# A change to a kernel

A Trainium2 kernel in Tile for eight cores. Each change is traced through the code before it is run; then its result is given, and at the end why.

## The inputs

From the reference program:

~~~python
kernel_name = 'mk_cond_resid_d2_seqx_r2_6e4bb0'
_drawn_inputs = setup_float32
def setup_float32(seed: int=0):
    np.random.seed(seed)
    _w = jnp.asarray
    def _rec_inputs():
        import jax
        import jax.numpy as jnp
        _rk = jax.random.key(0)
        x = -1.528e-05 + 0.9999 * jax.random.normal(jax.random.fold_in(_rk, 1), (128, 128, 512), jnp.float32)
        _lenS = 128 - jax.random.randint(jax.random.fold_in(_rk, 7), (128,), 0, max(1, 128 // 4) + 1, jnp.int32)
        _lenS2 = 128 - jax.random.randint(jax.random.fold_in(_rk, 8), (128,), 0, max(1, 128 // 4) + 1, jnp.int32)
        cond_1024 = -0.00608245 + 1.00131 * jax.random.normal(jax.random.fold_in(_rk, 11), (128, 512), jnp.float32)
        return (x, cond_1024)
    x, cond_1024 = _rec_inputs()
    def _L0_cond_setup():
        import jax, jax.numpy as jnp
        import numpy as np
        LATENT = 512
        key = jax.random.key(0)
        k1, k2, k3, k4 = jax.random.split(key, 4)
        B, T, D = (64, 256, LATENT)
        h_t = jax.random.normal(k1, (B, D), dtype=jnp.float32)
        z = jax.random.normal(k2, (B, T, D), dtype=jnp.float32)
        bound = 1.0 / np.sqrt(2 * D)
        W = jax.random.uniform(k3, (D, 2 * D), minval=-bound, maxval=bound, dtype=jnp.float32)
        b = jax.random.uniform(k4, (D,), minval=-bound, maxval=bound, dtype=jnp.float32)
        alpha = jnp.full((D,), 0.1, dtype=jnp.float32)
        return {'h_t': h_t, 'z': z, 'W': W, 'b': b, 'alpha': alpha}
    _L0_cond_all = _L0_cond_setup()
    _L0_cond_in = {k: v for k, v in _L0_cond_all.items() if k in ('W', 'b', 'alpha')}
    del _L0_cond_all
    def _L1_cond_setup():
        import jax, jax.numpy as jnp
        import numpy as np
        N, T, D, H = (64, 256, 512, 512)
        key = jax.random.key(0)
        k1, k2, k3, k4 = jax.random.split(key, 4)
        x = jax.random.normal(k1, (N, T, D), dtype=jnp.float32)
        h0 = jax.random.normal(k2, (N, H), dtype=jnp.float32)
        Wx = jax.random.normal(k3, (D, H), dtype=jnp.float32) / jnp.sqrt(jnp.float32(D))
        Wh = jax.random.normal(k4, (H, H), dtype=jnp.float32) / jnp.sqrt(jnp.float32(H))
        b = jnp.zeros((H,), dtype=jnp.float32)
        return {'x': x, 'h0': h0, 'Wx': Wx, 'Wh': Wh, 'b': b}
    _L1_cond_all = _L1_cond_setup()
    _L1_cond_in = {k: v for k, v in _L1_cond_all.items() if k in ('Wx', 'Wh', 'b')}
    del _L1_cond_all
    return {'x': x, 'cond_1024': cond_1024, 'L0_cond_W': _L0_cond_in['W'], 'L0_cond_b': _L0_cond_in['b'], 'L0_cond_alpha': _L0_cond_in['alpha'], 'L1_cond_Wx': _L1_cond_in['Wx'], 'L1_cond_Wh': _L1_cond_in['Wh'], 'L1_cond_b': _L1_cond_in['b']}
def setup_float32(seed=0):
    import zlib
    import numpy as np
    out = dict(_drawn_inputs(seed))
    spreads = {'L0_cond_alpha': (0.10000000149011612, 0.6), 'L1_cond_b': (0.0, 0.1)}
    factors = {'L0_cond_b': 26.719}
    for name, (base, spread) in spreads.items():
        noise = np.random.default_rng([zlib.crc32(name.encode()), seed]).standard_normal(out[name].shape)
        drawn = base * np.exp(spread * noise) if base else spread * noise
        out[name] = jnp.asarray(drawn.astype(out[name].dtype))
    for name, factor in factors.items():
        out[name] = (out[name] * factor).astype(out[name].dtype)
    return out
def setup_inputs():
    return {k: jnp.asarray(v).astype(jnp.bfloat16) for k, v in setup_float32(0).items()}
~~~

## The kernel

This version passes the check below.

~~~python
from concourse import bass, mybir
F32 = mybir.dt.float32
BF = mybir.dt.bfloat16
ACTF = mybir.ActivationFunctionType
ALU = mybir.AluOpType
ENG = mybir.EngineType
T = 128
NB = 16
D = 512
B = 16
LAG = 5
def input_shard_spec():
    return {
        "x": (("core_a", "core_b", "hbm"), None, None),
        "cond_1024": (("core_a", "core_b", "hbm"), None),
    }
def kernel(tc, ins, outs):
    nc = tc.nc
    out = outs[0]
    x = ins["x"]
    pe, act, dve, pool, sp = nc.tensor, nc.scalar, nc.vector, nc.gpsimd, nc.sync
    pid = nc.sync.partition_id()
    is0 = pid == 0
    from contextlib import ExitStack
    es = ExitStack()
    with es:
        cst = es.enter_context(tc.tile_pool(name="cst", bufs=1))
        recvp = es.enter_context(tc.tile_pool(name="recvp", bufs=1))
        ring = es.enter_context(tc.tile_pool(name="ring", bufs=1))
        psum = es.enter_context(tc.tile_pool(name="psum", bufs=1, space=bass.MemoryType.PSUM))
        ident = cst.tile([128, 128], BF, name="ident")
        wT = cst.tile([128, 8, 512], BF, name="wT")
        wx = cst.tile([128, 4, 512], BF, name="wx")
        wh = cst.tile([128, 4, 512], BF, name="wh")
        wnat = [cst.tile([128, 1024], BF, name=f"wnat{o}") for o in range(4)]
        zeros = cst.tile([128, 512], BF, name="zeros")
        condn = cst.tile([16, 512], BF, name="condn")
        small = cst.tile([12, 128], BF, name="small")
        cols = cst.tile([128, 12], F32, name="cols")
        leak = cst.tile([128, 4, 16], F32, name="leak")
        b1rep = cst.tile([128, 2, 4, 16], BF, name="b1rep")
        b0rep = cst.tile([128, 4, 8, 16], BF, name="b0rep")
        warm = cst.tile([128, 8], F32, name="warm")
        hinit = cst.tile([128, 4, 16], BF, name="hinit")
        GRP = ((0, 1), (1, 3), (3, 4))
        sg = [cst.tile([128, 16 * (b - a), 2], F32, name=f"sg{a}") for a, b in GRP]
        recv = [recvp.tile([128, 8, 512], BF, name=f"recv{j}") for j in range(NB)]
        def ptile(shape, dt, tag, bufs=1):
            return psum.tile(shape, dt, name=tag, tag=tag, bufs=bufs)
        def rtile(shape, dt, tag, bufs):
            return ring.tile(shape, dt, name=tag, tag=tag, bufs=bufs)
        u1 = ptile([128, 4, 8, 1, 16], F32, "u1")
        u2 = [ptile([128, 8, 2, 16], F32, f"u2{r}") for r in range(2)]
        u3 = ptile([128, 4, 8, 1, 16], F32, "u3")
        wbank = [ptile([128, 2, 4, 4, 16], F32, f"w{r}") for r in range(2)]
        def u_blk(g, j):
            if g == 1:
                return u2[j % 2]
            return (u1, u2, u3)[g][:, j % 4]
        def u_m(m, j):
            g, mm = ((0, 0), (1, 0), (1, 1), (2, 0))[m]
            return u_blk(g, j)[:, :, mm, :]
        xs_t = {}
        def load_x(j, eng=None):
            t = rtile([128, 512], BF, "xs", 4)
            (eng or sp).dma_start(out=t[:], in_=x[:, 8 * j:8 * j + 8, :].rearrange("b t d -> t b d"))
            xs_t[j] = t
        wf_t, w_t, xT_t, ZL_t, H0_t, X1_t, H1_t, YT_t, Y_t = ({} for _ in range(9))
        tt = ptile([128, 2, 4, 128], BF, "tt")
        def in_transpose(j, c):
            if c == 0:
                xT_t[j] = rtile([128, 4, 8, 16], BF, "xT", 4)
            pe.transpose(tt[:, 0, c, :], xs_t[j][:, 128 * c:128 * c + 128], ident[:])
        def in_evac(j, c, n=1):
            dve.tensor_copy(xT_t[j][:, c:c + n].rearrange("p c t b -> p c (t b)"), tt[:, 0, c:c + n, :])
        def zfill(j, c):
            if c == 0:
                ZL_t[j] = rtile([128, 8, 4, 16, 2], F32, "ZL", 3)
            pool.tensor_copy(ZL_t[j][:, :, c, :, 0], xT_t[j][:, c, :, :])
        def ubias(j, m, eng=None):
            (dve.tensor_copy if eng is None else eng.copy)(u_m(m, j), b0rep[:, m])
        def proj0(j, m, k):
            pe.matmul(u_m(m, j), wT[:, 4 + k, 128 * m:128 * m + 128], xT_t[j][:, k],
                      start=False, stop=False, skip_group_check=True)
        def wbias(q, h):
            if h == 0 and q not in w_t:
                wf_t[q] = wf_t[q % 2]
                w_t[q] = wf_t[q][:, 0]
            s = slice(2 * h, 2 * h + 2)
            dve.tensor_copy(w_t[q][:, s], b1rep[:])
        def proj1(q, m, k):
            j, h = divmod(q, 2)
            pe.matmul(w_t[q][:, :, m, :], wx[:, k, 128 * m:128 * m + 128],
                      X1_t[j][:, k, 4 * h:4 * h + 4, :],
                      start=False, stop=False, skip_group_check=True)
        def h0_prev(t, k):
            if t == 0:
                return hinit[:, k, :]
            j, i = divmod(t - 1, 8)
            return H0_t[j][:, k, i, :]
        def h1_prev(t, k):
            if t == 0:
                return hinit[:, k, :]
            j, i = divmod(t - 1, 8)
            return H1_t[j][:, k, i, :]
        def hl(t):
            j, i = divmod(t, 8)
            src = hinit[:] if t == 0 else H0_t[(t - 1) // 8][:, :, (t - 1) % 8, :]
            dve.tensor_tensor(ZL_t[j][:, i, :, :, 1], src, leak[:], ALU.mult)
        def mm0(t, k, m):
            j, i = divmod(t, 8)
            pe.matmul(u_m(m, j)[:, i, :], wT[:, k, 128 * m:128 * m + 128], h0_prev(t, k),
                      start=False, stop=False, skip_group_check=True)
        PH1 = [(0, 0), (0, 1), (0, 2), (0, 3)]
        PH2 = [(1, 0), (2, 0), (1, 1), (2, 1)]
        PH3 = [(3, 0), (3, 1), (1, 2), (2, 2), (3, 2), (1, 3), (2, 3), (3, 3)]
        v3 = None
        def l0_sig(t):
            j, i = divmod(t, 8)
            for g, (a, b) in enumerate(GRP):
                act.activation(sg[g][:, :, 1], u_blk(g, j)[:, i].rearrange("p c b -> p (c b)"), ACTF.Sigmoid)
        def l0_scan(t, vt):
            j, i = divmod(t, 8)
            for g, (a, b) in enumerate(GRP):
                dve.tensor_tensor_scan(vt[g][:].rearrange("p n w -> p (n w)"),
                                       sg[g][:].rearrange("p n w -> p (n w)"),
                                       ZL_t[j][:, i, a:b].rearrange("p c b w -> p (c b w)"),
                                       0.0, ALU.mult, ALU.add)
        def l0_tanh(t, vt):
            j, i = divmod(t, 8)
            if i == 0:
                H0_t[j] = rtile([128, 4, 8, 16], BF, "H0", 3)
            for g, (a, b) in enumerate(GRP):
                act.activation(H0_t[j][:, a:b, i, :], vt[g][:, :, 1].rearrange("p (c b) -> p c b", c=b - a), ACTF.Tanh)
        def x1add(a, b):
            j, i = divmod(a, 8)
            if i == 0:
                X1_t[j] = rtile([128, 4, 8, 16], BF, "X1", 4)
            s = slice(i, i + b - a)
            pool.tensor_tensor(X1_t[j][:, :, s, :], xT_t[j][:, :, s, :], H0_t[j][:, :, s, :], ALU.add)
        def mm1(t, m, k):
            q, i = divmod(t, 4)
            pe.matmul(w_t[q][:, i, m, :], wh[:, k, 128 * m:128 * m + 128], h1_prev(t, k),
                      start=False, stop=False, skip_group_check=True)
        def l1_act(t):
            q, i = divmod(t, 4)
            j, i8 = divmod(t, 8)
            if i8 == 0:
                H1_t[j] = rtile([128, 4, 8, 16], BF, "H1", 3)
            act.activation(H1_t[j][:, :, i8, :], w_t[q][:, i, :, :], ACTF.Tanh)
        def ysum(a, b):
            j, i = divmod(a, 8)
            if i == 0:
                YT_t[j] = rtile([128, 4, 8, 16], BF, "YT", 3)
            s = slice(i, i + b - a)
            pool.tensor_tensor(YT_t[j][:, :, s, :], X1_t[j][:, :, s, :], H1_t[j][:, :, s, :], ALU.add)
        def out_pe(j, c):
            if c == 0:
                Y_t[j] = rtile([128, 512], BF, "Y", 3)
            pe.transpose(tt[:, 1, c, :], YT_t[j][:, c].rearrange("p t b -> p (t b)"), ident[:])
        def out_evac(j, c):
            dve.tensor_copy(Y_t[j][:, 128 * c:128 * c + 128], tt[:, 1, c, :])
        cc = es.enter_context(tc.collective(replica_groups=[list(range(8))], shared_outs=[r[:] for r in recv], sems=NB))
        def send(j):
            inc = cc.remote_dma_broadcast_einops(recv[j][:], Y_t[j][:], remote_sem=cc.sems[j], repeat="R p f -> S p R f")
            cc.wait_inc(cc.sems[j], inc, acquire=[recv[j][:]])
        def store(j):
            for r in range(8):
                sp.dma_start(out=out[16 * r:16 * r + 16, 8 * j:8 * j + 8, :].rearrange("b t d -> t b d"),
                             in_=recv[j][:, r, :], cond=is0)
        def zero_bank(tile, n=1, w=512):
            for _ in range(n):
                pe.matmul(tile, zeros[:, 0:128], zeros[:, 0:w], start=True, stop=False, skip_group_check=True)
        W = ins["L0_cond_W"]
        with tc.manual_schedule(engines={ENG.PE, ENG.Activation, ENG.DVE, ENG.Pool}):
            sp.dma_start(out=wnat[0][:], in_=W[0:128, :])
            act.dma_start(out=wnat[1][:], in_=W[128:256, :])
            load_x(0)
            act.dma_start(out=wnat[2][:], in_=W[256:384, :])
            sp.dma_start(out=small[0:4, :], in_=ins["L0_cond_b"][:].rearrange("(c p) -> c p", c=4))
            act.dma_start(out=condn[:], in_=ins["cond_1024"][:, :])
            sp.dma_start(out=wnat[3][:], in_=W[384:512, :])
            dve.memset(zeros[:], 0.0)
            dve.memset(ident[:], 1.0)
            pool.affine_select(out=ident[:], in_=ident[:], pattern=[[-1, 128]], compare_op=ALU.is_equal,
                               fill=0.0, base=0, channel_multiplier=1)
            act.activation(warm[:], zeros[:, 0:8], ACTF.Sigmoid)
            sp.dma_start(out=small[4:8, :], in_=ins["L0_cond_alpha"][:].rearrange("(c p) -> c p", c=4))
            sp.dma_start(out=small[8:12, :], in_=ins["L1_cond_b"][:].rearrange("(c p) -> c p", c=4))
            load_x(1)
            sp.dma_start(out=wx[:], in_=ins["L1_cond_Wx"][:, :].rearrange("(k p) o -> p k o", p=128))
            load_x(2)
            sp.dma_start(out=wh[:], in_=ins["L1_cond_Wh"][:, :].rearrange("(k p) o -> p k o", p=128))
            for g in range(3):
                dve.memset(sg[g][:], 0.0)
            for u in (u1, u3):
                zero_bank(u[:].rearrange("p r t c b -> p (r t c b)"), 2)
            for u in u2:
                zero_bank(u[:].rearrange("p t c b -> p (t c b)"), 1, 256)
            def wtr(o, hf):
                n = 2 * o + 1 - hf
                pt = ptile([128, 2, 4, 128], BF, "v3") if n % 3 == 2 else \
                    wbank[n % 3][:].bitcast(BF).rearrange("p a t m b -> p (a t m b)").rearrange(
                        "p (a c n) -> p a c n", a=2, c=4)
                for kk in range(4):
                    pe.transpose(pt[:, 0, kk, :], wnat[o][:, 128 * (4 * hf + kk):128 * (4 * hf + kk) + 128], ident[:])
                (dve.tensor_copy if hf else act.copy)(wT[:, 4 * hf:4 * hf + 4, 128 * o:128 * o + 128], pt[:, 0])
            def pr(m):
                for k in range(4):
                    proj0(0, m, k)
            wtr(0, 1)
            wtr(0, 0)
            wtr(1, 1)
            for c in range(4):
                in_transpose(0, c)
            in_evac(0, 0, 4)
            for c in range(4):
                zfill(0, c)
            wtr(1, 0)
            pc = tt[:].rearrange("p a c n -> p a (c n)")
            for c in range(4):
                pe.transpose(pc[:, 1, 16 * c:16 * c + 16], condn[:, 128 * c:128 * c + 128], ident[:16, :16])
            pe.transpose(pc[:, 1, 64:76], small[:], ident[:12, :12])
            dve.tensor_copy(hinit[:].rearrange("p c b -> p (c b)"), pc[:, 1, 0:64])
            dve.tensor_copy(cols[:], pc[:, 1, 64:76])
            dve.tensor_copy(b0rep[:].rearrange("p m t b -> p m (t b)"), cols[:, 0:4].unsqueeze(2).to_broadcast([128, 4, 128]))
            for m in range(4):
                ubias(0, m, act)
            dve.tensor_scalar(leak[:], cols[:, 4:8].unsqueeze(2).to_broadcast([128, 4, 16]), -1.0, 1.0, ALU.mult, ALU.add)
            wtr(2, 1)
            wtr(2, 0)
            pr(0)
            pr(1)
            hl(0)
            wtr(3, 1)
            wtr(3, 0)
            pr(2)
            pr(3)
            dve.tensor_copy(b1rep[:], cols[:, 8:12].unsqueeze(1).unsqueeze(3).to_broadcast([128, 2, 4, 16]))
            for q in (0, 1):
                wf_t[q] = wbank[q]
                w_t[q] = wf_t[q][:, 0]
                zero_bank(wf_t[q][:].rearrange("p a t m b -> p (a t m b)"))
            for t in range(T + 24):
                j, i = divmod(t, 8)
                i4 = t % 4
                if i == 0 and j + 3 < NB:
                    load_x(j + 3)
                if i4 == 3 and t < T:
                    x1add(t - 3, t)
                late = [(0, 3)] if i == 7 else []
                ev = []
                if t < T:
                    for km in PH1:
                        if km not in late:
                            mm0(t, *km)
                c = i // 2
                if t < 2:
                    for cc_ in (2 * t, 2 * t + 1):
                        in_transpose(1, cc_)
                    ev.append(lambda t=t: in_evac(1, 2 * t, 2))
                elif j == 0 and i in (2, 3, 4, 5):
                    in_transpose(2, i - 2)
                    ev.append(lambda i=i: in_evac(2, i - 2))
                elif j > 0 and i % 2 == 0 and j + 2 < NB:
                    in_transpose(j + 2, c)
                    ev.append(lambda j=j, c=c: in_evac(j + 2, c))
                if i % 2 == 1 and j >= 2 and j - 2 < NB:
                    out_pe(j - 2, c)
                    ev.append(lambda j=j, c=c: out_evac(j - 2, c))
                if t < T:
                    for km in PH2 + PH3 + late:
                        mm0(t, *km)
                    v3 = ptile([128, 16, 2], F32, "v3")
                    vt = [rtile([128, 16, 2], F32, "v1", 1), rtile([128, 32, 2], F32, "v2", 1), v3]
                    l0_sig(t)
                    if j + 1 < NB and i in (1, 2, 5):
                        ubias(j + 1, (1, 2, 5).index(i), act)
                    l0_scan(t, vt)
                    l0_tanh(t, vt)
                    if j + 1 < NB and i == 6:
                        ubias(j + 1, 3, act)
                    if i4 in (2, 3):
                        wbias(t // 4, i4 - 2)
                    if t + 1 < T:
                        hl(t + 1)
                for e in ev:
                    e()
                if t > 0 and i4 == 0 and t <= T:
                    x1add(t - 1, t)
                la, lb = [], []
                s = t - LAG
                if 0 <= s < T:
                    la = [lambda m=m, k=k: mm1(s, m, k) for m in range(4) for k in range(4)]
                if i4 in (0, 1):
                    q = t // 4 - 1
                    if 0 <= q < T // 4:
                        lb = [lambda m=m, k=k: proj1(q, m, k) for m in (2 * i4, 2 * i4 + 1) for k in range(4)]
                elif j + 1 < NB:
                    m = (2, 3, 6, 7).index(i)
                    lb = [lambda k=k: proj0(j + 1, m, k) for k in range(4)]
                if t < 17:
                    need = (1600 if t < LAG else 1280) - 256 - 16 * len(la) - (64 if i4 in (0, 1) else 128) * len(lb)
                    need -= 256 if t < 2 else 128 if (t < 6 or t % 2 == 0) else 0
                    dz = wf_t[1 if t < LAG else (t - LAG) // 4][:, 1].rearrange("p t m b -> p (t m b)")
                    while need > 0:
                        n = min(need, 128)
                        lb.append(lambda n=n, dz=dz: pe.matmul(dz[:, 0:n], zeros[:, 0:128], zeros[:, 0:n], start=False, stop=False,
                                                        skip_group_check=True))
                        need -= n
                head = 8 if i4 == 0 else 9 if i == 2 else 13 if i == 7 else 0
                for f in la[:head]:
                    f()
                la = la[head:]
                na, nb = len(la), len(lb)
                ia = 0
                for ib in range(nb):
                    upto = (ib * na) // nb
                    for f in la[ia:upto]:
                        f()
                    ia = max(ia, upto)
                    lb[ib]()
                for f in la[ia:]:
                    f()
                if 0 <= s < T:
                    l1_act(s)
                if j + 1 < NB and i4 in (0, 2):
                    zfill(j + 1, i // 2)
                q = t // 4 - 2
                if 0 <= q < T // 4 and i4 in (1, 3):
                    a = 4 * q + (0 if i4 == 1 else 2)
                    ysum(a, a + 2)
                if i == 7 and j >= 2 and j - 2 < NB:
                    send(j - 2)
                    store(j - 2)
~~~

## The check

Each version is built for the chip and then run in the instruction-level simulator with its race detector on. The run must end, and the outputs must be finite and agree with the reference within bounds. A version can fail by a data race, a semaphore race, a deadlock, NaN or inf, wrong values, a read of memory that it has not written, or a refusal by the build. The simulator fills memory that was never written with NaN and refuses most reads of bytes that still belong to an earlier tile. Tile gives a tile its slot at its first write; tiles of one tag take their slots in the order in which the code first writes them, while other ready work may be reordered; a deadlock over slots is found when the kernel is built. The race detector takes semaphore waits and drains, with what follows from them, as order. Queue order serves between TensorE's matmuls and transposes, except in the row-tile case below; on another engine it does not order a compute instruction's write after an earlier compute instruction's read, whatever the distance. It also counts as data races, when nothing orders them, two engines on one PSUM bank and 32-partition quadrant, reads included; two matmuls from different row tiles of one tiling mode into one bank and quadrant; and two Pool instructions in which different Q7 cores both read or both write the same 16 partitions, the cores being counted from each operand's start partition. A wait on an engine's compute instruction covers its earlier compute instructions. Most reads of SBUF or PSUM bytes last written under another tensor's name are refused, padding included.

## Change 1, to the kernel above

~~~diff
--- before.py
+++ after.py
@@ -241,7 +241,8 @@
                 wf_t[q] = wbank[q]
                 w_t[q] = wf_t[q][:, 0]
                 zero_bank(wf_t[q][:].rearrange("p a t m b -> p (a t m b)"))
-            for t in range(T + 24):
+            hole, evac = [], []
+            for t in range(T + 25):
                 j, i = divmod(t, 8)
                 i4 = t % 4
                 if i == 0 and j + 3 < NB:
@@ -254,19 +255,23 @@
                     for km in PH1:
                         if km not in late:
                             mm0(t, *km)
+                for f in hole:
+                    f()
+                hole = []
                 c = i // 2
+                tr = []
                 if t < 2:
                     for cc_ in (2 * t, 2 * t + 1):
-                        in_transpose(1, cc_)
+                        tr.append(lambda cc_=cc_: in_transpose(1, cc_))
                     ev.append(lambda t=t: in_evac(1, 2 * t, 2))
                 elif j == 0 and i in (2, 3, 4, 5):
-                    in_transpose(2, i - 2)
+                    tr.append(lambda i=i: in_transpose(2, i - 2))
                     ev.append(lambda i=i: in_evac(2, i - 2))
                 elif j > 0 and i % 2 == 0 and j + 2 < NB:
-                    in_transpose(j + 2, c)
+                    tr.append(lambda j=j, c=c: in_transpose(j + 2, c))
                     ev.append(lambda j=j, c=c: in_evac(j + 2, c))
                 if i % 2 == 1 and j >= 2 and j - 2 < NB:
-                    out_pe(j - 2, c)
+                    tr.append(lambda j=j, c=c: out_pe(j - 2, c))
                     ev.append(lambda j=j, c=c: out_evac(j - 2, c))
                 if t < T:
                     for km in PH2 + PH3 + late:
@@ -284,8 +289,9 @@
                         wbias(t // 4, i4 - 2)
                     if t + 1 < T:
                         hl(t + 1)
-                for e in ev:
+                for e in evac:
                     e()
+                evac = ev
                 if t > 0 and i4 == 0 and t <= T:
                     x1add(t - 1, t)
                 la, lb = [], []
@@ -295,13 +301,22 @@
                 if i4 in (0, 1):
                     q = t // 4 - 1
                     if 0 <= q < T // 4:
-                        lb = [lambda m=m, k=k: proj1(q, m, k) for m in (2 * i4, 2 * i4 + 1) for k in range(4)]
-                elif j + 1 < NB:
-                    m = (2, 3, 6, 7).index(i)
-                    lb = [lambda k=k: proj0(j + 1, m, k) for k in range(4)]
+                        lb = [lambda q=q, n=n: proj1(q, n // 4, n % 4) for n in (range(0, 9) if i4 == 0 else range(9, 16))]
+                        if i4 == 0:
+                            hole, lb = lb[7:], lb[:7]
+                if j + 1 < NB and i4 > 0:
+                    m = (2, 3, 6, 7).index(i + (i4 == 1))
+                    pj = [lambda j=j, m=m, k=k: proj0(j + 1, m, k) for k in range(4)]
+                    if i4 == 1:
+                        hole = pj[:1]
+                    elif i4 == 2:
+                        lb, hole = pj[1:3], pj[3:]
+                    else:
+                        lb, hole = pj[:3], pj[3:]
                 if t < 17:
                     need = (1600 if t < LAG else 1280) - 256 - 16 * len(la) - (64 if i4 in (0, 1) else 128) * len(lb)
                     need -= 256 if t < 2 else 128 if (t < 6 or t % 2 == 0) else 0
+                    need -= 128
                     dz = wf_t[1 if t < LAG else (t - LAG) // 4][:, 1].rearrange("p t m b -> p (t m b)")
                     while need > 0:
                         n = min(need, 128)
@@ -320,16 +335,18 @@
                         f()
                     ia = max(ia, upto)
                     lb[ib]()
-                for f in la[ia:]:
+                for f in la[ia:] + tr:
                     f()
                 if 0 <= s < T:
                     l1_act(s)
-                if j + 1 < NB and i4 in (0, 2):
+                if j == 0 and i in (2, 3, 4, 5):
+                    zfill(1, i - 2)
+                if 0 < j < NB - 1 and i4 in (0, 2):
                     zfill(j + 1, i // 2)
                 q = t // 4 - 2
                 if 0 <= q < T // 4 and i4 in (1, 3):
                     a = 4 * q + (0 if i4 == 1 else 2)
                     ysum(a, a + 2)
-                if i == 7 and j >= 2 and j - 2 < NB:
-                    send(j - 2)
-                    store(j - 2)
+                if i == 0 and j >= 3 and j - 3 < NB:
+                    send(j - 3)
+                    store(j - 3)
~~~

### Trace

1. Hunks in order.
   - The loop runs `range(T + 25)`, with carried lists `hole` and `evac`.
   - `hole` (PE matmuls) runs after PH1. Transposes are collected in `tr`; they touch bank `tt` and set `xT_t`/`Y_t`.
   - Step t runs the evacuations collected at step t-1. These are DVE reads of `tt` and writes of tags xT and Y.
   - `proj1` is split 7 + 2 + 7 and `proj0` 1 + 2 + 1 or 3 + 1, between `lb` and `hole`. They touch the w banks and u1, u2, u3.
   - Filler shrinks by 128 columns.
   - `tr` is issued after `la`.
   - `zfill(1, ·)` moves to t = 2..5, and later blocks keep their places.
   - `send`/`store` move to `i == 0`, index `j - 3` (Y, recv, `cc.sems`).

2. Does the delayed evacuation find its names? At t=0 `tr` calls `in_transpose(1, 0)` and `(1, 1)`, which set `xT_t[1]` at the end of that step. At t=1 `for e in evac` runs `in_evac(1, 0, 2)`. At t=1 `tr` handles c=2,3, and `in_evac(1, 2, 2)` runs at t=2. Every lambda binds its j, c, t or i, so the later call uses the old values. Block 2 is transposed at t=2..5 and evacuated at t=3..6. Block 3 is transposed at t=8,10,12,14 and evacuated at t=9,11,13,15.

3. Is `xT_t[1]` read before it is written? `hole = pj[:1]` at t=1 is `proj0(1, 0, 0)`; it runs at t=2 after PH1 and needs c=0, written at t=1. At t=2 `lb = pj[1:3]` needs c=1 and c=2. The evacuation of c=2,3 is emitted at t=2 by `for e in evac`, ahead of the `lb` loop. The k=3 matmul runs at t=3. All reads follow their writes in the code, so the tracked dependences point the right way. For block 2, proj0 starts at t=10 while xT is complete at t=6. For block j+2 in general, xT completes at i=7 of block j.

4. `zfill(1, i - 2)` at t=2 reads c=0 (written t=1), at t=3 c=1, at t=4 c=2 (written t=2), at t=5 c=3. The first use of `ZL_t[1]` is `hl(8)`, emitted at t=7, and `rtile` runs at c=0, t=2. For j=1, `zfill(2, 0)` at t=8 reads data evacuated at t=3. The last is j=14, filling block 15 at i=0,2,4,6, as before. The old placement would have called `zfill(1, 0)` at t=0, before any evacuation; the new condition excludes that.

5. Are all 16 `proj0` matmuls of a block issued exactly once? The index `i + (i4 == 1)` gives: i=1 maps to m=0, i=2 to 0, i=3 to 1, i=5 to 2, i=6 to 2, i=7 to 3. For m=0: k0 by hole at i=2, k1 and k2 at i=2, k3 by hole at i=3. For m=1: k0..k2 at i=3, k3 at i=4. m=2 repeats this pattern at i=6 and i=7. For m=3: k0..k2 at i=7, and k3 at i=0 of the next block. Four each, none twice.

6. Bias before projection: `ubias(j + 1, ...)` at i=1,2,5 gives m=0,1,2, and at i=6 m=3. The earliest matmuls are at i=2, 3, 6, 7, each one step later, so no bias write erases a partial sum. The last k3 for m=3 runs at t=8(j+1) between PH1 and PH2, ahead of `l0_sig(t)`. PH1 has by then already added `mm0(t, 0, 3)` to the same columns. No `start=True` is issued in the loop on these banks, and the Trainium skill's PSUM page says a matmul without `first_mm` adds where the bit is set. Accumulation order therefore does not change the sum materially.

7. `proj1`: for q at t=4q+4, n=0..8 are built, 7 in `lb` and n=7,8 in `hole`; the latter run at t=4q+5 after PH1. n=9..15 go to `lb` at t=4q+5. Together that is 16. `X1_t` for steps t-4..t-1 is finished by `x1add(t - 1, t)`, emitted earlier at t=4q+4. The first `l1_act` of q is s=4q, at t=4q+5, after `lb`. `wbias(q)` sits at t=4q+2 and 4q+3. Does `hole` get overwritten while holding work? It is drained and set to `[]` at the head of each step, and slices make new lists. The last, q=31, has its hole set at t=128 and drained at t=129, outside `if t < T`.

8. Does the `tt` bank collide? It is 2·4·128·2 = 2048 bytes, one bank. At step t DVE evacuates what PE wrote at t-1, and PE's `tr` of step t is emitted after that. At t=1 `in_evac(1, 0, 2)` precedes transposes of c=2,3; at t=3 `in_evac(2, 0)` precedes `in_transpose(2, 1)`. In block 2, t=17 evacuates the input slice and then issues `out_pe(0, 0)`; t=18 evacuates that, then transposes the next input. Both halves are one tile, whose same-bank accesses on two engines are serialized. A transpose resets bits only in this bank, which is only overwritten. PE waits only on DVE instructions emitted earlier, so no cycle forms.

9. Slots. xT has 4: block j+2 is first written at i=1 of block j and replaces j-2, whose last read is `x1add` at i=0 of block j-1. xs has 4: at t=8, block 4 replaces block 0, consumed before the loop. ZL has 3, replacing a block finished two blocks earlier. Y has 3: Y[0] is written from t=18 and sent at t=24; Y[3] is written from t=42. First-write order stays by block index.

10. Send: `out_pe(0, 3)` is at t=23 and its evacuation at t=24, ahead of `send(0)` at the foot of t=24. At the end, `out_pe(15, 3)` is at t=143, evacuated at t=144, where j=18 gives `send(15)`. At t=152 j-3 is 16, excluded. Sixteen sends use sixteen semaphores, one each. The bodies of `send` and `store` are unchanged. YT: the last `ysum` of block 15 is at t=135 and `out_pe(15, 0)` at t=137.

11. Filler: `need` may become negative, which ends the `while` at once. Columns stay at most 128 inside `wf_t[...][:, 1]`, which nothing reads. `wf_t[2]` is set at t=10 and first taken at t=13. No new operand shape, engine or Pool start partition appears.

12. Weighing: no fault followed from any place. The riskiest new access is `proj0(1, 0, 2)` at t=2, reading a slice evacuated in that same step; `for e in evac` standing before the `lb` loop closes it. The carry of k=3 for m=3 into the next block closes at its place ahead of `l0_sig`. The forecast is that the version passes.

Verdict before the run: it passes the check (chance of passing: 93 in 100).

### Result

The version passed the check.

## Why change 1 passed

A near version read memory that it had not written, or went out of bounds:

~~~text
concourse.bass_interp.WorkerFailure: Worker process crashed during simulation: 1 (exit code 1), 2 (exit code 1), 3 (exit code 1), 4 (exit code 1), 5 (exit code 1), 6 (exit code 1), 7 (exit code 1), 8 (exit code 1)
Worker 1 raised RuntimeError: Attempt to read data for sbuf tensor xT_311 (id: 51) accessed memory that's uninitialized
(The other workers' errors are in this exception's `raised`, and on stderr.)
~~~

From that version to this one:

~~~diff
--- before.py
+++ after.py
@@ -340,5 +340,7 @@
                 if 0 <= s < T:
                     l1_act(s)
-                if j + 1 < NB and i4 in (0, 2):
+                if j == 0 and i in (2, 3, 4, 5):
+                    zfill(1, i - 2)
+                if 0 < j < NB - 1 and i4 in (0, 2):
                     zfill(j + 1, i // 2)
                 q = t // 4 - 2
~~~

The weak place is the first trip. The change runs `for e in evac` with the lists collected one step earlier, so `in_evac(1, 0, 2)`, collected at t=0, executes at t=1. The tile itself exists from t=0, because `tr` calls `in_transpose(1, 0)`, which sets `xT_t[1]`, before the `zfill` lines.

The near version kept `if j + 1 < NB and i4 in (0, 2):`. At t=0 that calls `zfill(1, 0)`, whose Pool copy reads `xT_t[1][:, 0]`. The code has emitted no write of that tile yet, so there is nothing for the read to depend on. Its message, "sbuf tensor xT_311" with "memory that's uninitialized", names a tile of tag `xT` and no instruction; `zfill(1, 0)` at t=0 is the only read of that tag which the hunk moves from before its write to after it.

The two versions differ only in this hunk. `if j == 0 and i in (2, 3, 4, 5):` starts `zfill(1, i - 2)` at t=2, after slices 0 and 1 were written at t=1; slices 2 and 3 are written at t=2 and read at t=4 and t=5. `hl(8)` needs `ZL_t[1]` only at t=7. Later blocks keep the old places, since block j+1's slices are complete before block j begins.

The deciding rule, from the code, the check and the message: a read must follow in code order the write that fills its bytes.

On a chip. No chip run of this version is shown, and a pass in the simulator leaves that open.

The trace in hindsight. The forecast was right. Step 4 decided it: it ran `zfill(1, ·)` by hand at t=2..5 and noted that the old placement would have read at t=0. One sentence of step 1 is false, without harm: "Filler shrinks by 128 columns" holds only at t=0 and t=1. `need` also depends on `len(lb)`, which falls, so the filler shrinks by 64 columns where `proj1` is split (t=4, 5, 8, 9 and so on), stays equal at `i4 == 3` and grows by 128 at `i4 == 2`; nothing reads those columns. Step 12 names `proj0(1, 0, 2)` at t=2 as the riskiest access; it is sound, but the near version broke at the `zfill` of step 4. The pass settles, for the simulator, the doubts on slots, on the shared `tt` bank and on the carried `hole` matmuls.

To carry over. When a copy that fills a tile is delayed by one loop step, recheck every reader of that tile at the first trip, including readers on other engines whose lines seem independent of the delay.
